# A change to a kernel

A Trainium2 kernel in raw Bass. Each change is traced through the code before it is run; then its result is given, and at the end why.

## The inputs

From the reference program:

~~~python
kernel_name = 'mk_vit_tower_postln_d2_tok_img768_r4_b79022'
~~~

The reference program's inputs, by name, type and shape:

~~~text
x: float32 [32, 3, 96, 96]
L0_tok_W: float32 [768, 192]
L0_tok_b: float32 [192]
L0_tok_positions: float32 [1, 192, 14, 14]
L0_tok_cls_embedding: float32 [1, 1, 192]
L0_attn_qkv_w: float32 [576, 192]
L0_attn_qkv_b: float32 [576]
L0_attn_ln_g: float32 [192]
L0_attn_ln_b: float32 [192]
L0_ffn_ln1_w: float32 [192]
L0_ffn_ln2_w: float32 [192]
L0_ffn_c_attn_w: float32 [576, 192]
L0_ffn_c_proj_w: float32 [192, 192]
L0_ffn_w_g: float32 [8, 192]
L0_ffn_c_fc: float32 [8, 192, 768]
L0_ffn_c_proj_e: float32 [8, 768, 192]
L1_attn_scale: float32 [12]
L1_attn_w_qkv: float32 [576, 192]
L1_attn_w_proj: float32 [192, 192]
L1_attn_b_proj: float32 [192]
L1_ffn_attn_q: float32 [4, 192, 768]
L1_ffn_attn_k: float32 [4, 192, 768]
L1_ffn_attn_v: float32 [4, 192, 768]
L1_ffn_attn_o: float32 [4, 768, 192]
L1_ffn_ffn_wi: float32 [4, 192, 768]
L1_ffn_ffn_wo: float32 [4, 768, 192]
L1_ffn_ln1: float32 [4, 192]
L1_ffn_ln2: float32 [4, 192]
L1_ffn_ln_f: float32 [192]
L1_ffn_rel_emb: float32 [32, 12]
L1_ffn_gate_w: float32 [2, 192, 8]
L1_ffn_moe_w1: float32 [2, 8, 192, 768]
L1_ffn_moe_w2: float32 [2, 8, 768, 192]
~~~

## The kernel

This version passes the check below. Parts that the changes do not touch are left out, as marked.

~~~python
from contextlib import ExitStack
import numpy as np
import concourse.bass as bass
from concourse import mybir
ALU = mybir.AluOpType
ACT = mybir.ActivationFunctionType
AX = mybir.AxisListType
F32 = mybir.dt.float32
BF16 = mybir.dt.bfloat16
I32 = mybir.dt.int32
U32 = mybir.dt.uint32
B, CIN, IMGSZ, PATCH = 32, 3, 96, 16
GRID = IMGSZ // PATCH
NTOK = GRID * GRID + 1
C = 192
KC = C // 2
H = 12
IPG = 3
TG = IPG * NTOK
G = -(-B // IPG)
# ... lines 21 to 24 left out
F = 768
FC = F // 128
E = 8
TOP_K = 2
CAP = TOP_K * T_REAL // E
CAP += CAP % 2
# ... lines 31 to 36 stand in the diff
RSQRT_SEED = 1597463007.0
NEIGH, CAUSAL, DIAG, T5 = 0, 1, 2, 3
NATT = 3 + LAYERS
class Att:
    def __init__(self, a):
        self.a = a
        self.t5 = a >= T5
        self.d = T5_D if self.t5 else SMALL_D
        self.rows = 64 if self.t5 else 32
        self.per_chunk = 128 // self.rows
        self.chunks = H // self.per_chunk
        self.items = self.chunks // 3
        self.proj = a != NEIGH
        self.pe_mask = not self.t5
        self.och = 128 if self.t5 else KC
        self.ochunks = H * self.d // self.och
# ... lines 53 to 64 left out
def ffn_runs(f):
    if f == 0:
        return list(range(E))
    return [-1] + (list(range(E)) if f - 1 in MOE_LAYERS else [])
def is_moe(f):
    return f == 0 or f - 1 in MOE_LAYERS
def att_order(a):
    s = ATTS[a]
    def qkv(g):
        return [[("Q", g, j)] for j in range(s.items)] + [[("K", g, j)] for j in range(s.items)] + \
               [[("V", g, j)] for j in range(s.items)]
    out = []
    if a == 0:
        out += [("TOK", 0), ("TOK", 1)]
    out.append(("A", 0))
    for x in qkv(0):
        out += x
# ... lines 82 to 137 stand in the diff
            key = (st, *step)
            if step[0] in ("TOK", "Q", "K", "V", "OT", "Y", "U"):
                proj[key] = len(proj)
            elif step[0] in ("S", "L", "CNT", "D"):
# ... lines 142 to 159 stand in the diff
R_LNG, R_LNB, R_BPROJ, R_LNF, R_POS, R_TOKB = range(6)
GAIN = {("att", 1): 0, ("ffn", 0): 1}
for _l in range(LAYERS):
    GAIN[("att", T5 + _l)] = 2 + 2 * _l
    GAIN[("ffn", 1 + _l)] = 3 + 2 * _l
NGAIN = 2 + 2 * LAYERS
WG = {0: 0, 2: 1, 4: 2}
QK_SMALL = 4 * 32 * 3
AWB_W = 4 * 2 * QK_SMALL + 2 * C
AWC_W = 2 * 2 * QK_SMALL + 2 * C + 2 * C
AWE_W = 3 * 2 * F
WO_W = FC * C
def tower(nc, patches, tok_w, consts, rows, gains, gates_w, head_scale, bias_src, edge,
          aw_neigh, aw_causal, aw_diag, aw_t5, wo_t5, w1_all, w2_all, out):
    with ExitStack() as ctx:
        def sb(name, shape, dt=F32):
            return ctx.enter_context(nc.sbuf_tensor(name, shape, dt))
        def ps(name, shape):
            return ctx.enter_context(nc.psum_tensor(name, shape, F32))
        def sem(name):
            return ctx.enter_context(nc.semaphore(name))
        x = sb("x", [TG, G, C])
        held = sb("held", [TG, G, C])
        xn = sb("xn", [TG, G, C])
# ... lines 184 to 186 left out
        tokw = sb("tokw", [128, PCH, C])
        const = sb("const", [TG, K_WIDTH])
        row = sb("row", [TG, 6, C])
        gain = sb("gain", [KC, 2, NGAIN])
        gatew = sb("gatew", [KC, 2, 3, E])
        hscale = sb("hscale", [KC, QK_SMALL])
        identb = sb("identb", [TG, TG], BF16)
        maskb = sb("maskb", [TG, 3, 3, TG], BF16)
        relbias = sb("relbias", [TG, H, TG])
        aw = sb("aw", [128, 2, AWE_W])
        wo = sb("wo", [128, 2, WO_W])
        w1 = sb("w1", [KC, FW_RING, 2 * F])
# ... lines 199 to 207 stand in the diff
        hid = sb("hid", [128, 2, FC, 4 * TG])
# ... lines 209 to 219 stand in the diff
        atf = sb("atf", [TG, G, 2])
        gap = sb("gap", [TG, G])
        egap = sb("egap", [TG, G])
        p1 = sb("p1", [TG, G])
        p2 = sb("p2", [TG, G])
        hot1 = sb("hot1", [TG, G, E])
        hot2 = sb("hot2", [TG, G, E])
        both = sb("both", [TG, G, E])
        cnt = sb("cnt", [TG, 2, G, E])
        cw = sb("cw", [TG, G, E])
# ... lines 230 to 233 left out
        ps_pt = ps("ps_pt", [128, 512])
        ps_o = ps("ps_o", [128, 2, 512])
        const_in = sem("const_in")
        patch_in = [sem(f"patch_in{i}") for i in range(PATCH_RING)]
        aw_in = [sem(f"aw_in{i}") for i in range(2)]
# ... lines 239 to 245 stand in the diff
        proj_taken = [sem(f"proj_taken{i}") for i in range(2)]
        score_full = sem("score_full")
        score_taken = [sem(f"score_taken{i}") for i in range(2)]
        shifted = sem("shifted")
        prob_ready = sem("prob_ready")
        pt_full = sem("pt_full")
        pt_taken = sem("pt_taken")
        o_full = sem("o_full")
        o_ready = sem("o_ready")
        gap_ready = sem("gap_ready")
# ... lines 256 to 262 stand in the diff
        band = const[:, K_BAND:K_BAND + TG]
        before_m = const[:, K_BEFORE:K_BEFORE + TG]
        ones_m = const[:, K_ONES:K_ONES + TG]
        iota = const[:, K_IOTA:K_IOTA + G * E].rearrange("p (g e) -> p g e", g=G)
        def aw_part(slot, at, n):
            return aw[:, slot, at:at + 2 * n].rearrange("p (c n) -> p c n", c=2)
        def tokens(g, n=1):
            return slice(g * TG, (g + n) * TG)
        def v_of(a):
            return v64 if ATTS[a].t5 else v16
        def unit(a, g, u):
            return (a * G + g) * 4 + u
        NCONST = 10
        def last_item(table, st):
            return max(n for key, n in table.items() if key[0] == st)
        block = ctx.enter_context(nc.Block())
        @block.sync
        def _(sp):
            for dst, src in ((const[:], consts), (tokw[:], tok_w), (row[:], rows), (gain[:], gains),
                             (gatew[:], gates_w), (hscale[:], head_scale), (relbias[:], bias_src),
                             (xband[KC:KC + 1, 0, 0, :], edge), (xband[KC:KC + 1, 1, 0, :], edge),
                             (onesr[:], consts[0:1, K_ONES:K_ONES + 2])):
                sp.dma_start(dst, src).then_inc(const_in, 16)
            def load_patch(g):
                if g >= PATCH_RING:
                    sp.wait_ge(proj_full, PROJ[(("att", 0), "TOK", g - PATCH_RING)] + 1)
                sp.dma_start(patch[:, g % PATCH_RING, :, :], patches[g]).then_inc(patch_in[g % PATCH_RING], 16)
            def load_aw(a):
                if a >= 2:
                    st = ("att", a - 2)
                    sp.wait_ge(proj_full, last_item(PROJ, st) + 1)
                src = (aw_neigh, aw_causal, aw_diag)[a] if a < T5 else aw_t5[a - T5]
                sp.dma_start(aw[0:src.shape[0], a % 2, 0:src.shape[1]], src).then_inc(aw_in[a % 2], 16)
                if a >= T5:
                    sp.dma_start(wo[:, a % 2, :], wo_t5[a - T5]).then_inc(aw_in[a % 2], 16)
            def load_fw(r):
                s = r % FW_RING
                if r >= FW_RING:
                    f = max(f for f in RUN0 if RUN0[f] <= r - FW_RING)
                    k = r - FW_RING - RUN0[f]
                    sp.wait_ge(score_full, SCORE[(("ffn", f), "D", k, G - 1)] + 1)
                sp.dma_start(w1[:, s, :], w1_all[r]).then_inc(fw_in[s], 16)
                sp.dma_start(w2[:, s, :], w2_all[r]).then_inc(fw_in[s], 16)
            for g in range(PATCH_RING):
                load_patch(g)
            load_aw(0)
            for g in range(PATCH_RING, G):
                load_patch(g)
            load_aw(1)
            for r in range(FW_RING):
                load_fw(r)
            for st in stages():
                if st[0] == "att" and st[1] + 2 < NATT:
                    load_aw(st[1] + 2)
                if st[0] == "ffn":
                    for k in range(len(ffn_runs(st[1]))):
                        if RUN0[st[1]] + k + FW_RING < NRUNS:
# ... lines 320 to 326 stand in the diff
        def _(pe):
            def proj_bank(key):
                n = PROJ[key]
                if n >= 2:
                    pe.wait_ge(proj_taken[n % 2], n // 2)
                return ps_proj[:, n % 2, :]
            def proj_out(key):
                n = PROJ[key]
                pe.wait_ge(proj_taken[n % 2], n // 2 + 1)
            def score_bank(key):
                n = SCORE[key]
                if n >= 2:
                    pe.wait_ge(score_taken[n % 2], n // 2)
# ... lines 340 to 346 stand in the diff
                for c in range(2):
                    last = pe.transpose(ps_turn[0:KC, c * TG:(c + 1) * TG], src[:, g, c * KC:(c + 1) * KC], ident)
                if st == ("att", NEIGH):
                    for c in range(2):
                        last = pe.matmul(ps_turn[0:KC, (2 + c) * TG:(3 + c) * TG], src[:, g, c * KC:(c + 1) * KC],
                                         band, start=True, stop=True)
                last.then_inc(turn_full, 1)
            def att_step(st, step):
                a = st[1]
                s = ATTS[a]
                kind, g = step[0], step[1]
                par = g % 2
                key = (st, *step)
                if kind == "A":
                    turn(st, g)
                elif kind == "TOK":
                    bank = proj_bank(key)
                    pe.wait_ge(patch_in[g % PATCH_RING], 16 * (g // PATCH_RING + 1))
                    for c in range(PCH):
                        last = pe.matmul(bank[0:TG, 0:C], patch[:, g % PATCH_RING, c, :], tokw[:, c, :],
                                         start=(c == 0), stop=(c == PCH - 1))
                    last.then_inc(proj_full, 1)
                elif kind in ("Q", "K"):
                    j = step[2]
                    bank = proj_bank(key)
                    pe.wait_ge(xt_ready, TURNED[(st, "A", g)] + 1)
# ... lines 373 to 378 left out
                    for i in range(3):
                        m = 3 * j + i
                        terms = []
                        for w, banded in parts:
                            for c in range(2):
                                k = KC + 1 if a == NEIGH and c == 0 else KC
                                src = xband[0:k, par, c, :] if banded else xt[0:k, c, tokens(g)]
                                terms.append((w[0:k, c, m * 128:(m + 1) * 128], src))
                        for n, (w, src) in enumerate(terms):
                            last = pe.matmul(bank[:, i * TG:(i + 1) * TG], w, src, start=(n == 0),
                                             stop=(n == len(terms) - 1))
                    last.then_inc(proj_full, 1)
                elif kind == "V":
# ... lines 392 to 394 left out
                    at = (4 if s.t5 or a != NEIGH else 8) * (F if s.t5 else QK_SMALL)
                    w = aw_part(a % 2, at, width)
                    n = width // s.items
                    for c in range(2):
                        k = KC + 1 if a == NEIGH and c == 0 else KC
                        last = pe.matmul(bank[0:TG, 0:n], xt[0:k, c, tokens(g)], w[0:k, c, j * n:(j + 1) * n],
                                         start=(c == 0), stop=(c == 1))
                    last.then_inc(proj_full, 1)
                elif kind == "S":
                    u = step[2]
                    bank = score_bank(key)
                    if u == 0:
                        for what in ("Q", "K", "V"):
                            for j in range(s.items):
# ... lines 409 to 412 left out
                    for i, (c, p) in enumerate(s.heads(u)):
                        last = pe.matmul(bank[0:TG, i * TG:(i + 1) * TG], qt[p:p + s.rows, par, c, :],
                                         kt[p:p + s.rows, par, c, :], start=not s.pe_mask, stop=True,
                                         skip_group_check=True)
                    last.then_inc(score_full, 1)
                elif kind == "PT":
                    u = step[2]
                    n = unit(a, g, u)
                    pe.wait_ge(prob_ready, n + 1)
# ... lines 422 to 428 stand in the diff
                    pe.wait_ge(pt_taken, unit(a, g, u) + 1)
                    if u == 0 and a * G + g:
                        pe.wait_ge(o_ready, a * G + g)
                    v = v_of(a)
# ... lines 433 to 439 stand in the diff
                elif kind == "OT":
                    j = step[2]
                    bank = proj_bank(key)
                    pe.wait_ge(o_ready, a * G + g + 1)
                    n = s.ochunks // s.items
                    for i in range(n):
                        m = j * n + i
                        last = pe.transpose(bank[0:s.och, i * TG:(i + 1) * TG],
                                            o[:, par, m * s.och:(m + 1) * s.och], ident)
                    last.then_inc(proj_full, 1)
                elif kind == "Y":
                    bank = proj_bank(key)
                    for j in range(s.items):
                        proj_out((st, "OT", g, j))
                    if s.t5:
                        w = wo[:, a % 2, :].rearrange("p (c n) -> p c n", c=FC)
                    else:
                        w = aw_part(a % 2, 4 * QK_SMALL + 2 * C, C)
                    for c in range(s.ochunks):
                        last = pe.matmul(bank[0:TG, 0:C], ot[0:s.och, par, c, :], w[0:s.och, c, :],
                                         start=(c == 0), stop=(c == s.ochunks - 1))
                    last.then_inc(proj_full, 1)
            def ffn_step(st, step):
                f = st[1]
                kind = step[0]
# ... lines 465 to 467 left out
                elif kind == "L":
                    g = step[1]
                    bank = score_bank(key)
                    pe.wait_ge(xt_ready, TURNED[(st, "A", g)] + 1)
                    for c in range(2):
                        last = pe.matmul(bank[0:TG, 0:E], xt[0:KC, c, tokens(g)], gatew[:, c, WG[f], :],
                                         start=(c == 0), stop=(c == 1))
                    last.then_inc(score_full, 1)
                elif kind == "CNT":
# ... lines 477 to 479 left out
                    pe.matmul(bank[0:TG, 0:G * E], before_m, rhs, start=True, stop=True)
                    pe.matmul(bank[0:TG, G * E:2 * G * E], ones_m, rhs, start=True, stop=True).then_inc(score_full, 1)
                elif kind == "U":
                    _, k, b, m = step
                    r = RUN0[f] + k
                    slot = r % FW_RING
# ... lines 486 to 494 stand in the diff
                                         start=(c == 0), stop=(c == 1))
                    last.then_inc(proj_full, 1)
                elif kind == "D":
                    _, k, g = step
                    r = RUN0[f] + k
                    slot = r % FW_RING
                    bank = score_bank(key)
                    b = min(g // 4, 2)
                    if g == BLOCKS[b][0]:
                        for m in range(FC - 2, FC):
                            proj_out((st, "U", k, b, m))
                    at = (g - BLOCKS[b][0]) * TG
                    w = w2[:, slot, :].rearrange("p (c n) -> p c n", c=FC)
                    for m in range(FC):
                        last = pe.matmul(bank[0:TG, 0:C], hid[:, (3 * r + b) % 2, m, at:at + TG], w[:, m, :],
                                         start=(m == 0), stop=(m == FC - 1))
                    last.then_inc(score_full, 1)
            pe.wait_ge(const_in, 16 * NCONST)
            pe.wait_ge(setup_done, 1)
# ... lines 514 to 523 left out
        def _(act):
# ... lines 525 to 528 left out
            def turned(st, g):
                n = TURNED[(st, "A", g)]
                act.wait_ge(turn_full, n + 1)
                if st in GAIN:
                    for c in range(2):
                        last = act.activation(xt[0:KC, c, tokens(g)], ps_turn[0:KC, c * TG:(c + 1) * TG], ACT.Copy,
                                              scale=gain[:, c, GAIN[st]:GAIN[st] + 1])
                else:
                    last = act.activation(xt[0:KC, :, tokens(g)],
                                          ps_turn[0:KC, 0:2 * TG].rearrange("p (c n) -> p c n", c=2), ACT.Copy)
                    if st == ("att", NEIGH):
                        last = act.activation(xband[0:KC, g % 2, :, :],
                                              ps_turn[0:KC, 2 * TG:4 * TG].rearrange("p (c n) -> p c n", c=2), ACT.Copy)
                last.then_inc(xt_ready, 1)
            act.wait_ge(const_in, 16 * NCONST)
            act.wait_ge(setup_done, 1)
            gates = 0
            for st in stages():
                for step in order(st):
                    kind = step[0]
                    key = (st, *step)
                    if kind == "A":
                        turned(st, step[1])
                    elif kind in ("Q", "K"):
                        bank, taken = take_proj(key)
                        j = step[2]
# ... lines 555 to 569 stand in the diff
                        act.activation(probt[:, u % 2, :, :], ps_pt[0:TG, 0:3 * TG].rearrange("p (c n) -> p c n", c=3),
                                       ACT.Copy).then_inc(pt_taken, 1)
                    elif kind == "OT":
                        bank, taken = take_proj(key)
                        _, g, j = step
                        s = ATTS[st[1]]
                        n = s.ochunks // s.items
                        act.activation(ot[0:s.och, g % 2, j * n:(j + 1) * n, :],
                                       bank[0:s.och, 0:n * TG].rearrange("p (c n) -> p c n", c=n),
                                       ACT.Copy).then_inc(taken, 1)
                    elif kind == "GATE":
                        gates += 1
                        act.wait_ge(gap_ready, gates)
                        act.activation(egap[:], gap[:], ACT.Exp).then_inc(egap_ready, 1)
                    elif kind == "U":
                        bank, taken = take_proj(key)
                        _, k, b, m = step
                        r = RUN0[st[1]] + k
# ... lines 588 to 593 stand in the diff
            def link(ins):
                steps[0] += 1
                ins.then_inc(dve_step, 1)
                dve.wait_ge(dve_step, steps[0])
# ... lines 598 to 626 stand in the diff
                return ps_proj[:, n % 2, :], proj_taken[n % 2], n // 2 + 1
            def take_score(key):
                n = SCORE[key]
                dve.wait_ge(score_full, n + 1)
                return ps_score[:, n % 2, :], score_taken[n % 2], n // 2 + 1
            def softmax_shift(st, step, t5_units):
# ... lines 633 to 639 stand in the diff
                link(dve.tensor_reduce(negmax[:], scores, AX.X, ALU.max, negate=True))
                ins = dve.tensor_tensor(dst, scores, negmax[:].unsqueeze(2).to_broadcast([TG, 3, TG]), ALU.add)
                if ATTS[a].t5:
                    tell(ins, shifted, unit(a - T5, g, u) + 1)
                else:
                    tell(ins, taken, value)
            def divide(a, g):
# ... lines 647 to 649 left out
                view = ps_o[0:TG, :, 0:n].rearrange("p b (h d) -> p b h d", h=6)
                link(dve.reciprocal(rden[:].rearrange("p (b h) -> p b h", b=2), view[:, :, :, s.d]))
                for b in range(2):
                    ins = dve.tensor_tensor(
                        o[:, g % 2, b * 6 * s.d:(b + 1) * 6 * s.d].rearrange("p (h d) -> p h d", h=6),
                        view[:, b, :, 0:s.d],
                        rden[:, 6 * b:6 * b + 6].unsqueeze(2).to_broadcast([TG, 6, s.d]), ALU.mult)
# ... lines 657 to 675 stand in the diff
                for i in range(3):
                    link(dve.tensor_copy(maskb[:, a, i, :], const[:, at:at + TG]))
            link(dve.tensor_tensor(relbias[:], relbias[:],
                                   const[:, K_BLOCK:K_BLOCK + TG].unsqueeze(1).to_broadcast([TG, H, TG]), ALU.add))
            link(dve.memset(v64[:], 1.0))
# ... lines 681 to 687 stand in the diff
                k = KC + 1 if a == NEIGH else KC
                if a == NEIGH:
                    s = float(SMALL_D) ** -0.5
                    link(dve.tensor_scalar(aw[0:k, 0, 0:n], aw[0:k, 0, 0:n], 1.2 * s, None, ALU.mult))
                    ins = dve.tensor_scalar(aw[0:k, 0, n:2 * n], aw[0:k, 0, n:2 * n], -0.2 * s, None, ALU.mult)
                elif a == CAUSAL:
                    ins = dve.tensor_scalar(aw[0:k, 1, 0:n], aw[0:k, 1, 0:n], float(SMALL_D) ** -0.5, None, ALU.mult)
                else:
                    w = aw_part(0, 0, QK_SMALL)[0:k]
                    ins = dve.tensor_tensor(w, w, hscale[:].unsqueeze(1).to_broadcast([k, 2, QK_SMALL]), ALU.mult)
                tell(ins, aw_scaled, a + 1)
            gates = 0
            for st in stages():
                if st[0] == "att" and st[1] < T5:
                    scale_weights(st[1])
                for step in order(st):
                    kind = step[0]
                    key = (st, *step)
                    if kind == "TOK":
# ... lines 707 to 722 stand in the diff
                    elif kind == "PV" and step[2] == 3:
# ... lines 724 to 749 stand in the diff
                        tell(dve.tensor_copy(logit[:, g, :], bank[0:TG, 0:E]), taken, value)
                        link(dve.max(best[:, g, :], logit[:, g, :]))
                        link(dve.max_index(best_at[:, g, :], best[:, g, :], logit[:, g, :]))
                        if g == G - 1:
                            link(dve.tensor_copy(atf[:], best_at[:, :, 0:2]))
                            for k, hot in enumerate((hot1, hot2)):
                                link(dve.tensor_tensor(hot[:], iota, atf[:, :, k:k + 1].to_broadcast([TG, G, E]),
                                                       ALU.is_equal))
                            if st[1] == 0:
                                tell(dve.tensor_tensor(both[:], hot1[:], hot2[:], ALU.add), hot_ready, 1)
                    elif kind == "CNT":
                        bank, taken, value = take_score(key)
                        tell(dve.tensor_copy(cnt[:].rearrange("p a g e -> p (a g e)"), bank[0:TG, 0:2 * G * E]),
                             taken, value)
# ... lines 764 to 766 left out
                    elif kind == "GATE":
# ... lines 768 to 776 left out
                        if st[1] == 0:
                            link(dve.scalar_tensor_tensor(
                                out=cw[:].rearrange("p g e -> p (g e)"),
                                in0=cnt[:, 0, :, :].rearrange("p g e -> p (g e)"), scalar=float(CAP),
                                in1=cw[:].rearrange("p g e -> p (g e)"), op0=ALU.is_lt, op1=ALU.mult))
                    elif kind == "D":
                        _, k, g = step
                        f = st[1]
                        runs = ffn_runs(f)
                        bank, taken, value = take_score(key)
                        e = runs[k]
                        if e < 0:
                            ins = dve.tensor_tensor(x[:, g, :], bank[0:TG, 0:C], x[:, g, :], ALU.add)
                        else:
                            ins = dve.scalar_tensor_tensor(out=x[:, g, :], in0=bank[0:TG, 0:C],
                                                           scalar=cw[:, g, e:e + 1], in1=x[:, g, :], op0=ALU.mult,
# ... lines 793 to 799 stand in the diff
    z = np.zeros((G * IPG, NTOK, PD), np.float32)
    p = x.reshape(B, CIN, GRID, PATCH, GRID, PATCH).transpose(0, 2, 4, 1, 3, 5).reshape(B, GRID * GRID, PD)
    z[:B, 1:] = p
    patches = z.reshape(G, TG, PCH, 128).transpose(0, 3, 2, 1)
# ... lines 804 to 837 left out
    hs = np.broadcast_to(np.repeat(f["L1_attn_scale"], 32)[None], (KC, QK_SMALL))
# ... lines 839 to 896 left out
~~~

## The check

Each version is built for the chip and then run in the instruction-level simulator with its race detector on. The run must end, and the outputs must be finite and agree with the reference within bounds. A version can fail by a data race, a semaphore race, a deadlock, NaN or inf, wrong values, a read of memory that it has not written, or a refusal by the build. The simulator fills memory that was never written with NaN and refuses most reads of bytes that still belong to an earlier tile.

## Change 1, to the kernel above

~~~diff
--- before.py
+++ after.py
@@ -31,6 +31,7 @@
 LAYERS = 4
 MOE_LAYERS = (1, 3)
 NEG = -1.0e30
+LN_EPS, RMS_EPS = 1e-5, 1e-6
 SMALL_D = C // H
 T5_D = 64
 BLOCKS = [(0, 4), (4, 4), (8, 3)]
@@ -82,56 +83,92 @@
     if a == 0:
         out.append(("TOK", 2))
     out.append(("A", 1))
-    for g in range(G):
-        fill = []
-        if s.proj and g >= 1:
-            fill += [[("OT", g - 1, j)] for j in range(s.items)]
-        if g + 1 < G:
-            fill += qkv(g + 1)
-        if a == 0 and g + 3 < G:
-            fill.append([("TOK", g + 3)])
-        if s.proj and g >= 1:
-            fill.append([("Y", g - 1)])
-        if g + 2 < G:
-            fill.append([("A", g + 2)])
-        main = [[("S", g, 0), ("S", g, 1)], [("PT", g, 0)], [("S", g, 2)], [("PV", g, 0), ("PT", g, 1)],
-                [("S", g, 3)], [("PV", g, 1), ("PT", g, 2)], [("PV", g, 2)], [("PT", g, 3)], [("PV", g, 3)]]
-        gaps = [0, 2, 4, 6, 7]
-        n, k = len(fill), 0
-        for i, m in enumerate(main):
-            out += m
-            if i in gaps:
-                upto = n * (gaps.index(i) + 1) // len(gaps)
-                for x in fill[k:upto]:
-                    out += x
-                k = upto
-    if s.proj:
-        out += [("OT", G - 1, j) for j in range(s.items)] + [("Y", G - 1)]
+    units = 4 * G
+    for n in range(units + 3):
+        g, u = divmod(n, 4)
+        if u == 0:
+            fill = []
+            if s.proj and 2 <= g:
+                fill += [[("OT", g - 2, j)] for j in range(s.items)]
+            if a == 0 and g + 3 < G:
+                fill.append([("TOK", g + 3)])
+            more = qkv(g + 1) if g + 1 < G else []
+            fill += more[:len(more) // 2]
+            if s.proj and 2 <= g:
+                fill.append([("Y", g - 2)])
+            fill += more[len(more) // 2:]
+            if a in (NEIGH, DIAG) and g >= 3:
+                fill.append([("N2", g - 3)])
+            if g + 2 < G:
+                fill.append([("A", g + 2)])
+            count, given, gap = len(fill), 0, 0
+        steps = []
+        if n < units:
+            steps.append([("S", g, u)])
+        if 1 <= n <= units:
+            steps.append([("E", (n - 1) // 4, (n - 1) % 4)])
+        if 2 <= n < units + 2:
+            steps.append([("PT", (n - 2) // 4, (n - 2) % 4)])
+        if 3 <= n:
+            steps.append([("PV", (n - 3) // 4, (n - 3) % 4)])
+        gaps = 4 * len(steps)
+        for x in steps:
+            out += x
+            if x[0][0] == "E":
+                continue
+            gap += 1
+            upto = -(-count * gap // 12)
+            for y in fill[given:upto]:
+                out += y
+            given = max(given, min(upto, count))
+        if u == 3:
+            for y in fill[given:]:
+                out += y
+            given = count
+    for y in fill[given:]:
+        out += y
+    last = [G - 2, G - 1] if s.proj else []
+    if s.proj and ("Y", G - 2) in out:
+        last = [G - 1]
+    for g in last:
+        out += [("OT", g, j) for j in range(s.items)] + [("Y", g)]
+    if a in (NEIGH, DIAG):
+        out += [("N2", g) for g in range(G) if ("N2", g) not in out]
     return out
 def ffn_order(f):
     out = []
-    for g in range(G):
-        out.append(("A", g))
-        if is_moe(f):
-            out.append(("L", g))
-    if f == 0:
-        out.append(("CNT",))
-    if is_moe(f):
-        out.append(("GATE",))
     runs = ffn_runs(f)
-    blocks = [(k, b) for k in range(len(runs)) for b in range(len(BLOCKS))]
     before = []
-    for k, b in blocks:
-        for m in range(FC):
-            out.append(("U", k, b, m))
-            if m and before:
-                out.append(before.pop(0))
-        before = [("D", k, g) for g in range(BLOCKS[b][0], sum(BLOCKS[b]))]
-    return out + before
+    for k in range(len(runs)):
+        for b, (g0, n) in enumerate(BLOCKS):
+            if k == 0 and not (f == 0 and b == 2):
+                for g in range(g0, g0 + n):
+                    out.append(("A", g))
+                    if f == 0:
+                        out.append(("L", g))
+            if f == 0 and (k, b) == (0, 1):
+                out += [("U", k, b, m) for m in range(FC)]
+                for g in range(BLOCKS[2][0], G):
+                    out += [("A", g), ("L", g)]
+                out += [("CNT",), ("GATE",)] + before
+                before = [("D", k, g) for g in range(g0, g0 + n)]
+                continue
+            for m in range(FC):
+                out.append(("U", k, b, m))
+                if m and before:
+                    out.append(before.pop(0))
+            out += before
+            before = [("D", k, g) for g in range(g0, g0 + n)]
+            if f and is_moe(f) and (k, b) == (0, 2):
+                out += [("L", g) for g in range(G)] + [("GATE",)]
+    out += before
+    if f == LAYERS:
+        out += [("N2", g) for g in range(G)]
+    return out
 def order(stage):
     return att_order(stage[1]) if stage[0] == "att" else ffn_order(stage[1])
 def numbered():
-    proj, score, turned, ready = {}, {}, {}, {}
+    proj, score, turned, ready, norms = {}, {}, {}, {}, {}
     every = stages()
     for st, after in zip(every, every[1:] + [None]):
         for step in order(st):
@@ -142,18 +179,19 @@
                 score[key] = len(score)
             elif step[0] == "A":
                 turned[key] = len(turned)
-            if step[0] == "TOK":
-                ready[(st, step[1])] = len(ready)
-            elif after and (step[0] == "Y" or (st == ("att", NEIGH) and step[0] == "PV" and step[2] == 3)
-                            or (step[0] == "D" and step[1] == len(ffn_runs(st[1])) - 1)):
-                ready[(after, step[2] if step[0] == "D" else step[1])] = len(ready)
-    return proj, score, turned, ready
-PROJ, SCORE, TURNED, READY = numbered()
+            if step[0] in ("TOK", "Y", "N2") or (st == ("att", NEIGH) and step[0] == "PV" and step[2] == 3) \
+                    or (step[0] == "D" and step[1] == len(ffn_runs(st[1])) - 1):
+                g = step[2] if step[0] == "D" else step[1]
+                norms[(st, step[0], g)] = len(norms)
+                ready[(st if step[0] == "TOK" else after, g)] = len(norms) - 1
+    return proj, score, turned, ready, norms
+PROJ, SCORE, TURNED, READY, NORMS = numbered()
+NORM_RING = 6
 RUN0 = {0: 0}
 for _f in range(LAYERS):
     RUN0[_f + 1] = RUN0[_f] + len(ffn_runs(_f))
 NRUNS = RUN0[LAYERS] + len(ffn_runs(LAYERS))
-FW_RING = 3
+FW_RING = 2
 PATCH_RING = 3
 K_IDENT, K_BAND, K_BLOCK, K_CAUSAL, K_DIAG, K_BEFORE, K_ONES, K_IOTA = [TG * i for i in range(8)]
 K_WIDTH = 7 * TG + G * E
@@ -199,9 +237,9 @@
         w2 = sb("w2", [128, FW_RING, FC * C])
         qt = sb("qt", [128, 2, 6, TG])
         kt = sb("kt", [128, 2, 6, TG])
-        v64 = sb("v64", [TG, 2, H, T5_D + 1])
-        v16 = sb("v16", [TG, 2, H, SMALL_D + 1])
-        prob = sb("prob", [TG, 2, 3, TG])
+        v64 = sb("v64", [TG, 3, H, T5_D + 1])
+        v16 = sb("v16", [TG, 3, H, SMALL_D + 1])
+        prob = sb("prob", [TG, 3, 3, TG])
         probt = sb("probt", [TG, 2, 3, TG])
         o = sb("o", [TG, 2, F])
         ot = sb("ot", [128, 2, 6, TG])
@@ -209,11 +247,11 @@
         negmax = sb("negmax", [TG, 3])
         rden = sb("rden", [TG, H])
         stat = sb("stat", [TG, 6])
-        mv = sb("mv", [TG, 2])
-        var = sb("var", [TG, 1])
-        rs = sb("rs", [TG, 1])
-        tmp = sb("tmp", [TG, 1])
-        wide = sb("wide", [TG, C])
+        mv = sb("mv", [TG, NORM_RING, 2])
+        var = sb("var", [TG, NORM_RING])
+        rs = sb("rs", [TG, NORM_RING])
+        tmp = sb("tmp", [TG, 2])
+        wide = sb("wide", [TG, NORM_RING, C])
         logit = sb("logit", [TG, G, E])
         best = sb("best", [TG, G, 8])
         best_at = sb("best_at", [TG, G, 8], U32)
@@ -239,7 +277,9 @@
         fw_in = [sem(f"fw_in{i}") for i in range(FW_RING)]
         setup_done = sem("setup_done")
         aw_scaled = sem("aw_scaled")
-        xn_ready = sem("xn_ready")
+        stats_ready = sem("stats_ready")
+        norm_done = sem("norm_done")
+        pool_step = sem("pool_step")
         turn_full = sem("turn_full")
         xt_ready = sem("xt_ready")
         proj_full = sem("proj_full")
@@ -256,7 +296,6 @@
         egap_ready = sem("egap_ready")
         hot_ready = sem("hot_ready")
         gate_ready = sem("gate_ready")
-        out_ready = sem("out_ready")
         out_done = sem("out_done")
         dve_step = sem("dve_step")
         ident = const[:, K_IDENT:K_IDENT + TG]
@@ -320,7 +359,7 @@
                             load_fw(RUN0[st[1]] + k + FW_RING)
             for g in range(G):
                 n = min(TG, T_REAL - g * TG)
-                sp.wait_ge(out_ready, g + 1)
+                sp.wait_ge(norm_done, READY[(None, g)] + 1)
                 sp.dma_start(out[g * TG:g * TG + n, :], xn[0:n, g, :]).then_inc(out_done, 16)
             sp.wait_ge(out_done, 16 * G)
         @block.tensor
@@ -340,7 +379,7 @@
                 return ps_score[:, n % 2, :]
             def turn(st, g):
                 n = TURNED[(st, "A", g)]
-                pe.wait_ge(xn_ready, READY[(st, g)] + 1)
+                pe.wait_ge(norm_done, READY[(st, g)] + 1)
                 if n:
                     pe.wait_ge(xt_ready, n)
                 src = x if st == ("att", DIAG) else xn
@@ -422,7 +461,7 @@
                     if n:
                         pe.wait_ge(pt_taken, n)
                     for i in range(3):
-                        last = pe.transpose(ps_pt[0:TG, i * TG:(i + 1) * TG], prob[:, u % 2, i, :], ident)
+                        last = pe.transpose(ps_pt[0:TG, i * TG:(i + 1) * TG], prob[:, n % 3, i, :], ident)
                     last.then_inc(pt_full, 1)
                 elif kind == "PV":
                     u = step[2]
@@ -433,7 +472,7 @@
                     for i, (c, p) in enumerate(s.heads(u)):
                         h = s.head(c, p)
                         at = (h % 6) * (s.d + 1)
-                        last = pe.matmul(ps_o[0:TG, h // 6, at:at + s.d + 1], probt[:, u % 2, i, :], v[:, par, h, :],
+                        last = pe.matmul(ps_o[0:TG, h // 6, at:at + s.d + 1], probt[:, u % 2, i, :], v[:, (a * G + g) % 3, h, :],
                                          start=True, stop=True, skip_group_check=True)
                     if u == 3:
                         last.then_inc(o_full, 1)
@@ -486,9 +525,9 @@
                     bank = proj_bank(key)
                     if m == 0 and b == 0:
                         pe.wait_ge(fw_in[slot], 32 * (r // FW_RING + 1))
-                        if k == 0:
-                            pe.wait_ge(xt_ready, TURNED[(st, "A", G - 1)] + 1)
                     g0, n = BLOCKS[b]
+                    if m == 0 and k == 0:
+                        pe.wait_ge(xt_ready, TURNED[(st, "A", g0 + n - 1)] + 1)
                     w = w1[:, slot, :].rearrange("p (c n) -> p c n", c=2)
                     for c in range(2):
                         last = pe.matmul(bank[:, 0:n * TG], w[:, c, m * 128:(m + 1) * 128], xt[0:KC, c, tokens(g0, n)],
@@ -555,15 +594,15 @@
                         dst = qt if kind == "Q" else kt
                         act.activation(dst[:, step[1] % 2, 3 * j:3 * j + 3, :],
                                        bank[:, 0:3 * TG].rearrange("p (c n) -> p c n", c=3), ACT.Copy).then_inc(taken, 1)
-                    elif kind == "S":
+                    elif kind == "E":
                         _, g, u = step
                         a = st[1]
-                        n = SCORE[key]
+                        n = SCORE[(st, "S", g, u)]
                         if ATTS[a].t5:
                             act.wait_ge(shifted, unit(a - T5, g, u) + 1)
                         else:
                             act.wait_ge(score_taken[n % 2], n // 2 + 1)
-                        act.activation(prob[:, u % 2, :, :], prob[:, u % 2, :, :], ACT.Exp).then_inc(prob_ready, 1)
+                        act.activation(prob[:, unit(a, g, u) % 3, :, :], prob[:, unit(a, g, u) % 3, :, :], ACT.Exp).then_inc(prob_ready, 1)
                     elif kind == "PT":
                         _, g, u = step
                         act.wait_ge(pt_full, unit(st[1], g, u) + 1)
@@ -588,6 +627,54 @@
                         n = BLOCKS[b][1] * TG
                         func = ACT.Relu if ffn_runs(st[1])[k] < 0 else ACT.Gelu
                         act.activation(hid[:, (3 * r + b) % 2, m, 0:n], bank[:, 0:n], func).then_inc(taken, 1)
+        @block.gpsimd
+        def _(pool):
+            steps = [0]
+            def link(ins):
+                steps[0] += 1
+                ins.then_inc(pool_step, 1)
+                pool.wait_ge(pool_step, steps[0])
+            pool.wait_ge(const_in, 16 * NCONST)
+            pool.wait_ge(setup_done, 1)
+            for (st, kind, g), n in NORMS.items():
+                m = n % NORM_RING
+                v, r, t = var[:, m:m + 1], rs[:, m:m + 1], tmp[:, 0:1]
+                pool.wait_ge(stats_ready, n + 1)
+                for _ in range(3):
+                    link(pool.tensor_tensor(t, r, r, ALU.mult))
+                    link(pool.tensor_tensor(t, t, v, ALU.mult))
+                    link(pool.tensor_scalar(t, t, -0.5, 1.5, ALU.mult, ALU.add))
+                    link(pool.tensor_tensor(r, r, t, ALU.mult))
+                mean, xg, xng = mv[:, m, 0:1], x[:, g, :], xn[:, g, :]
+                def centred(dst, src):
+                    return pool.tensor_scalar(dst, src, mean, r, ALU.subtract, ALU.mult)
+                def scaled(dst, src):
+                    return pool.tensor_scalar(dst, src, r, None, ALU.mult)
+                if kind == "TOK":
+                    link(centred(xng, xg))
+                    link(pool.tensor_tensor(xng, xng, row[:, R_LNG, :], ALU.mult))
+                    last = pool.tensor_tensor(xng, xng, row[:, R_LNB, :], ALU.add)
+                elif kind == "N2":
+                    if st == ("att", NEIGH):
+                        last = centred(xng, xg)
+                    elif st == ("att", DIAG):
+                        last = scaled(xng, xg)
+                    else:
+                        last = centred(xng, held[:, g, :])
+                elif st in (("att", NEIGH), ("att", DIAG)):
+                    link(centred(xg, wide[:, m, :]))
+                    last = pool.tensor_copy(held[:, g, :], xg)
+                elif st == ("ffn", 0):
+                    last = centred(xg, wide[:, m, :])
+                elif st == ("att", CAUSAL):
+                    last = centred(xng, xg)
+                elif st == ("ffn", LAYERS):
+                    link(scaled(xng, xg))
+                    link(pool.tensor_tensor(xng, xng, row[:, R_LNF, :], ALU.mult))
+                    last = pool.tensor_tensor(held[:, g, :], held[:, g, :], xng, ALU.add)
+                else:
+                    last = scaled(xng, xg)
+                last.then_inc(norm_done, 1)
         @block.vector
         def _(dve):
             steps = [0]
@@ -598,29 +685,25 @@
             def tell(ins, which, value):
                 ins.then_inc(which, 1)
                 dve.wait_ge(which, value)
-            def stats(src):
+            def start_norm(key, src, rms, eps):
+                n = NORMS[key]
+                m = n % NORM_RING
+                if rms is None:
+                    rms = False
                 link(dve.bn_stats(stat[:], src))
-                link(dve.bn_aggr(mv[:], stat[:]))
-            def rsqrt(eps):
-                link(dve.tensor_scalar(var[:], var[:], eps, None, ALU.add))
-                link(dve.tensor_scalar(rs[:].bitcast(I32), var[:].bitcast(I32), -0.5, RSQRT_SEED, ALU.mult, ALU.add))
-                for _ in range(3):
-                    link(dve.tensor_tensor(tmp[:], rs[:], rs[:], ALU.mult))
-                    link(dve.scalar_tensor_tensor(out=tmp[:], in0=tmp[:], scalar=-0.5, in1=var[:], op0=ALU.mult,
-                                                  op1=ALU.mult))
-                    link(dve.scalar_tensor_tensor(out=rs[:], in0=tmp[:], scalar=1.5, in1=rs[:], op0=ALU.add,
-                                                  op1=ALU.mult))
-            def layer_norm(dst, src, eps=1e-5):
-                stats(src)
-                link(dve.tensor_copy(var[:], mv[:, 1:2]))
-                rsqrt(eps)
-                return dve.tensor_scalar(dst, src, mv[:, 0:1], rs[:], ALU.subtract, ALU.mult)
-            def rms_norm(dst, src, eps=1e-6):
-                stats(src)
-                link(dve.scalar_tensor_tensor(out=var[:], in0=mv[:, 0:1], scalar=mv[:, 0:1], in1=mv[:, 1:2],
-                                              op0=ALU.mult, op1=ALU.add))
-                rsqrt(eps)
-                return dve.tensor_scalar(dst, src, rs[:], None, ALU.mult)
+                link(dve.bn_aggr(mv[:, m, :], stat[:]))
+                v, r = var[:, m:m + 1], rs[:, m:m + 1]
+                if rms:
+                    link(dve.scalar_tensor_tensor(out=mv[:, m, 1:2], in0=mv[:, m, 0:1], scalar=mv[:, m, 0:1],
+                                                  in1=mv[:, m, 1:2], op0=ALU.mult, op1=ALU.add))
+                link(dve.tensor_scalar(v, mv[:, m, 1:2], eps, None, ALU.add))
+                tell(dve.tensor_scalar(r.bitcast(I32), v.bitcast(I32), -0.5, RSQRT_SEED, ALU.mult, ALU.add),
+                     stats_ready, n + 1)
+            def norm_slot(key):
+                n = NORMS[key]
+                if n >= NORM_RING:
+                    dve.wait_ge(norm_done, n - NORM_RING + 1)
+                return n % NORM_RING
             def take_proj(key):
                 n = PROJ[key]
                 dve.wait_ge(proj_full, n + 1)
@@ -633,7 +716,7 @@
                 a, (_, g, u) = st[1], step
                 bank, taken, value = take_score((st, *step))
                 scores = bank[0:TG, 0:3 * TG].rearrange("p (h k) -> p h k", h=3)
-                dst = prob[:, u % 2, :, :]
+                dst = prob[:, unit(a, g, u) % 3, :, :]
                 if ATTS[a].t5:
                     tell(dve.tensor_tensor(dst, scores, relbias[:, 3 * u:3 * u + 3, :], ALU.add), taken, value)
                     scores = dst
@@ -657,19 +740,6 @@
                     if b == 0:
                         link(ins)
                 tell(ins, o_ready, a * G + g + 1)
-            def turn_number(st, g):
-                return READY[(st, g)] + 1
-            def after_ffn(f, g):
-                if f == 0:
-                    link(dve.tensor_tensor(wide[:], held[:, g, :], x[:, g, :], ALU.add))
-                    tell(layer_norm(x[:, g, :], wide[:]), xn_ready, turn_number(("att", DIAG), g))
-                elif f < LAYERS:
-                    tell(rms_norm(xn[:, g, :], x[:, g, :]), xn_ready, turn_number(("att", T5 + f), g))
-                else:
-                    link(rms_norm(wide[:], x[:, g, :]))
-                    link(dve.tensor_tensor(wide[:], wide[:], row[:, R_LNF, :], ALU.mult))
-                    link(dve.tensor_tensor(wide[:], wide[:], held[:, g, :], ALU.add))
-                    tell(layer_norm(xn[:, g, :], wide[:]), out_ready, g + 1)
             dve.wait_ge(const_in, 16 * NCONST)
             link(dve.tensor_copy(identb[:], ident))
             for a, at in enumerate((K_BLOCK, K_CAUSAL, K_DIAG)):
@@ -681,7 +751,7 @@
             link(dve.memset(v16[:], 1.0))
             link(dve.memset(xt[KC:KC + 1, 0, :], 1.0))
             link(dve.tensor_tensor(row[:, R_POS, :], row[:, R_POS, :], row[:, R_TOKB, :], ALU.add))
-            tell(dve.memset(tmp[:], 0.0), setup_done, 1)
+            tell(dve.memset(rden[:], 0.0), setup_done, 1)
             def scale_weights(a):
                 dve.wait_ge(aw_in[a % 2], 16 * (a // 2 + 1))
                 n = 2 * QK_SMALL
@@ -707,16 +777,14 @@
                         g = step[1]
                         bank, taken, value = take_proj(key)
                         tell(dve.tensor_tensor(x[:, g, :], bank[0:TG, 0:C], row[:, R_POS, :], ALU.add), taken, value)
-                        link(layer_norm(xn[:, g, :], x[:, g, :]))
-                        link(dve.tensor_tensor(xn[:, g, :], xn[:, g, :], row[:, R_LNG, :], ALU.mult))
-                        tell(dve.tensor_tensor(xn[:, g, :], xn[:, g, :], row[:, R_LNB, :], ALU.add),
-                             xn_ready, turn_number(st, g))
+                        norm_slot((st, "TOK", g))
+                        start_norm((st, "TOK", g), x[:, g, :], False, LN_EPS)
                     elif kind == "V":
                         _, g, j = step
                         bank, taken, value = take_proj(key)
                         s = ATTS[st[1]]
                         hs = H // s.items
-                        tell(dve.tensor_copy(v_of(st[1])[:, g % 2, j * hs:(j + 1) * hs, 0:s.d],
+                        tell(dve.tensor_copy(v_of(st[1])[:, (st[1] * G + g) % 3, j * hs:(j + 1) * hs, 0:s.d],
                                              bank[0:TG, 0:hs * s.d].rearrange("p (h d) -> p h d", h=hs)), taken, value)
                     elif kind == "S":
                         softmax_shift(st, step, 0)
@@ -724,26 +792,30 @@
                         g = step[1]
                         divide(st[1], g)
                         if st[1] == NEIGH:
-                            link(dve.tensor_tensor(wide[:], o[:, g % 2, 0:C], x[:, g, :], ALU.add))
-                            link(layer_norm(x[:, g, :], wide[:]))
-                            link(dve.tensor_copy(held[:, g, :], x[:, g, :]))
-                            tell(layer_norm(xn[:, g, :], x[:, g, :]), xn_ready, turn_number(("att", CAUSAL), g))
+                            m = norm_slot((st, "PV", g))
+                            link(dve.tensor_tensor(wide[:, m, :], o[:, g % 2, 0:C], x[:, g, :], ALU.add))
+                            start_norm((st, "PV", g), wide[:, m, :], False, LN_EPS)
                     elif kind == "Y":
                         g, a = step[1], st[1]
                         bank, taken, value = take_proj(key)
                         y = bank[0:TG, 0:C]
+                        m = norm_slot((st, "Y", g))
                         if a == DIAG:
-                            tell(dve.scalar_tensor_tensor(out=wide[:], in0=x[:, g, :], scalar=2.0, in1=y, op0=ALU.mult,
-                                                          op1=ALU.add), taken, value)
-                            link(dve.tensor_tensor(wide[:], wide[:], row[:, R_BPROJ, :], ALU.add))
-                            link(layer_norm(x[:, g, :], wide[:]))
-                            link(dve.tensor_copy(held[:, g, :], x[:, g, :]))
-                            tell(rms_norm(xn[:, g, :], x[:, g, :]), xn_ready, turn_number(("att", T5), g))
+                            tell(dve.scalar_tensor_tensor(out=wide[:, m, :], in0=x[:, g, :], scalar=2.0, in1=y,
+                                                          op0=ALU.mult, op1=ALU.add), taken, value)
+                            link(dve.tensor_tensor(wide[:, m, :], wide[:, m, :], row[:, R_BPROJ, :], ALU.add))
+                            start_norm((st, "Y", g), wide[:, m, :], False, LN_EPS)
                         else:
                             tell(dve.tensor_tensor(x[:, g, :], y, x[:, g, :], ALU.add), taken, value)
-                            norm = layer_norm if a == CAUSAL else rms_norm
-                            f = 0 if a == CAUSAL else a - T5 + 1
-                            tell(norm(xn[:, g, :], x[:, g, :]), xn_ready, turn_number(("ffn", f), g))
+                            start_norm((st, "Y", g), x[:, g, :], a >= T5, RMS_EPS if a >= T5 else LN_EPS)
+                    elif kind == "N2":
+                        g = step[1]
+                        before = "PV" if st == ("att", NEIGH) else "Y" if st[0] == "att" else "D"
+                        dve.wait_ge(norm_done, NORMS[(st, before, g)] + 1)
+                        norm_slot((st, "N2", g))
+                        rms = st == ("att", DIAG)
+                        src = held[:, g, :] if st[0] == "ffn" else x[:, g, :]
+                        start_norm((st, "N2", g), src, rms, RMS_EPS if rms else LN_EPS)
                     elif kind == "L":
                         g = step[1]
                         bank, taken, value = take_score(key)
@@ -793,7 +865,12 @@
                                                            op1=ALU.add)
                         tell(ins, taken, value)
                         if k == len(runs) - 1:
-                            after_ffn(f, g)
+                            m = norm_slot((st, "D", g))
+                            if f == 0:
+                                link(dve.tensor_tensor(wide[:, m, :], held[:, g, :], x[:, g, :], ALU.add))
+                                start_norm((st, "D", g), wide[:, m, :], False, LN_EPS)
+                            else:
+                                start_norm((st, "D", g), x[:, g, :], True, RMS_EPS)
 def lay_out(inp):
     f = {k: np.asarray(v) for k, v in inp.items()}
     x = f["x"]
~~~

### Trace

1. The hunks, in order.
 - Adds `LN_EPS, RMS_EPS`.
 - `att_order` becomes a unit pipeline over n with S(n), E(n-1), PT(n-2), PV(n-3), plus N2 steps. `ffn_order` interleaves A, L, U, D.
 - `numbered` adds NORMS; `NORM_RING` is 6; `FW_RING` goes 3 to 2.
 - `v64`, `v16`, `prob` get three slots; `mv`, `var`, `rs`, `wide` get six.
 - `stats_ready`, `norm_done`, `pool_step` replace `xn_ready`, `out_ready`.
 - SP and PE wait on `norm_done`; `prob` and `v` indices change; U waits on `xt_ready` per block.
 - ACT's exp moves to "E". A gpsimd block runs Newton steps and normalisation. DVE only starts norms.

2. Space in bytes per partition. `wide` +3840, `v64` +3120, `v16` +816, `prob` +1332, small rings about +100. The FFN ring falls by 6144 + 4608 = 10752. The total shrinks.

3. Attention order by hand, G=11, units=44. n=0: S0. n=1: S1, E0. n=2: S2, E1, PT0. n=3: S3, E2, PT1, PV0, then the flush at u==3. S(g+1,0) at n=4g+4 therefore follows all of Q, K, V of g+1. Tail: n=44 has E43, PT42, PV41; n=45 has PT43, PV42; n=46 has PV43. The g=11 fill holds OT(9), Y(9) and N2(8) where applicable; `last` becomes [10]. Each step appears once.

4. Can DVE overwrite `prob[:, n%3]` before PE transposes unit n-3? DVE waits `score_full` for S(n). PT(n-3) sits at pipeline step n-1, ahead of S(n) on PE. The Trainium skill's TensorE page says matmuls start and complete in program order. PT(n-3) itself waited `prob_ready`, so the exp is covered too. Closed by `dve.wait_ge(score_full, n + 1)`.

5. `probt[:, u % 2]`: ACT writes unit n after `pt_full` n+1. PV(n-2) is at pipeline step n+1, PT(n) at n+2, so the reader is finished. `ps_pt` is guarded by `pe.wait_ge(pt_taken, n)`.

6. V slots `(a*G+g)%3`: V(g+1) is copied in g's fill, from n=4g. The slot's former holder is g-2, whose last PV is at n=4g-2, earlier on PE. PV(g-1,3) at n=4g+2 uses a different slot. Stage a+1 continues the same count with all old PVs done. The ones column comes from both full memsets.

7. `qt`/`kt` by parity: Q(g+1) starts after S(g-1,3) at 4g-1. `o[g%2]`: OT(g-2) lies in g's fill, ended by n=4g+3, while divide(g) follows PV(g,3) at 4g+6. OT(g-2) needs `o_ready` from divide(g-2), at 4g-2, earlier. `ot` slots are a whole period apart. `ps_o`: PV(g,0) at 4g+3 follows divide(g-1) at 4g+2, with the wait `o_ready, a*G+g`. `xband`: A(g+2) follows Q(g), K(g). All hold.

8. Does E wait correctly? Non-T5 waits `score_taken[n % 2]` at `n // 2 + 1` with n = SCORE of S; that value is produced only by unit n, since PE's bank wait chains n+2 after n. T5 uses `shifted`, rising by one per unit. E always follows its S in the common order, so no cycle.

9. FFN, f=0: A,L 0..3; U(0,0,*); A,L 4..7; U(0,1,*); A,L 8..10; CNT; GATE; D(0,0..3); then U(0,2,*) with D(0,4..7). `hid`: blocks 0 and 1 fill slots 0 and 1; U(0,2,0) reuses slot 0 only after D(0,3). Later blocks pop five Ds during m=1..5, at most four exist. D with `cw` follows GATE. For a MoE f>0, run 0 uses e=-1 and needs no `cw`; L and GATE come before run 1. U waits for A at the end of its own block: g 3, 7, 10, all earlier. D's two `proj_out` waits name consecutive PROJ numbers, so both parities are covered.

10. `FW_RING` 2: load r waits for the last D of r-2, and is issued by SP at run r-2. The `fw_in` target is 32*(r//2+1), and each slot has one pair in flight. Run r+1 is already queued, so waiting on run r does not block it. `load_aw(a+2)` waits for stage a's last projection, which SP meets in stage order. No cycle.

11. NORMS numbering and DVE's walk both follow `order(st)`, so `stats_ready` n+1 matches Pool's dictionary order. Does a slot get reused early? Norm 6 waits `norm_done` 1, meaning norm 0 finished; norm n waits n-5. `wide[:, m, :]` is written only after `norm_slot`. Every `start_norm` has a preceding `norm_slot`. READY: N2 overwrites PV/Y/D of the same (after, g), so the last norm is awaited; SP uses `READY[(None, g)]`.

12. Pool against itself: the skill warns that consecutive Pool instructions are no barrier between cores. Each dependent pair goes through `link`, which waits `pool_step`. The unwaited `last` reads mean, `r` or rows, while the next norm first writes `tmp`, which `last` does not touch. `tmp` is written before read, so dropping its memset is harmless. No Pool operand is in PSUM; shapes are [TG,1] and [TG,C].

13. Pool against DVE on `x` and `held`. TOK: Pool reads x[g]; DVE only reads it at PV; Pool writes it after `stats_ready`. CAUSAL Y: DVE writes x[g]; Pool's N2 read ended before `norm_done`, which PE's A(g) waited for, and Y's `proj_full` carries that to DVE. FFN D has the same chain through A and U. DIAG Y reads Pool's x via A, Q and Y. `held` in ffn 0 is read by DVE, which waited `norm_done` in NEIGH's N2. Final stage: Pool adds into `held`, DVE waits for the D norm before its N2 statistics. `xn[g]` is rewritten only after PE's A(g), carried by PE completion and `stats_ready`.

14. Values: Newton becomes r*(1.5 - 0.5*r²*v), the same formula. LN keeps the mean; RMS forms mean²+var in `mv` and scales without the mean. Branches per stage match the removed code: NEIGH LN+LN, DIAG LN+RMS, CAUSAL LN, T5 RMS, last LN after the weighted add. Epsilons match too.

15. Removed blocks: `out_ready` and `xn_ready` have replacements at each printed use. Printed fragments show no fall-through problem for N2 on PE or ACT; the PE dispatch lines are left out. Forecast: no fault met. The riskiest new access is DVE's write of `prob[:, n%3]` without a direct wait on PT, closed by `score_full` following PT(n-3) on PE; next is Pool's shared `x`, closed by the `norm_done` chain.

Verdict before the run: it passes the check (chance of passing: 86 in 100).

### Result

The version passed the check.

## Why change 1 passed

A near version deadlocked:

~~~text
DeadlockException: Deadlock detected!
simulate(): machine quiescent with 67 timeline(s) still parked — deadlock:
  core 0 I-13416: parked on SemWait { wait: SyncWait { sync_type: semaphore, id: 115, ant_name: Some("proj_full"), wait_mode: sem_ge_imm, wait_value: Some(100), wait_reg: None }, receive_overhead_ns: 8 }
  core 0 I-17425: parked on SemWait { wait: SyncWait { sync_type: semaphore, id: 110, ant_name: Some("stats_ready"), wait_mode: sem_ge_imm, wait_value: Some(45), wait_reg: None }, receive_overhead_ns: 35 }
[cut]
~~~

From that version to this one:

~~~diff
--- before.py
+++ after.py
@@ -526,7 +526,7 @@
                     if m == 0 and b == 0:
                         pe.wait_ge(fw_in[slot], 32 * (r // FW_RING + 1))
-                        if k == 0:
-                            pe.wait_ge(xt_ready, TURNED[(st, "A", G - 1)] + 1)
                     g0, n = BLOCKS[b]
+                    if m == 0 and k == 0:
+                        pe.wait_ge(xt_ready, TURNED[(st, "A", g0 + n - 1)] + 1)
                     w = w1[:, slot, :].rearrange("p (c n) -> p c n", c=2)
                     for c in range(2):
~~~

The easiest place to break is the first FFN projection. `ffn_order` now puts only A of groups 0 to 3 before U(0,0,*). PE runs one in-order program, so U may wait only for turns already issued. `pe.wait_ge(xt_ready, TURNED[(st, "A", g0 + n - 1)] + 1)` does so, asking for groups 3, 7 and 10 in turn. For ffn 0 the first value is 22+3+1 = 26.

The near version kept `TURNED[(st, "A", G - 1)] + 1`, which is 33, on block 0. Only 26 turns can then have been issued. The other seven stand behind that wait on the same engine, so it never ends.

The message fits by count. Projections before ffn 0 number 11 TOK + 33 Q/K/V, then 55 in CAUSAL, 99 in all. `proj_full` 100 is therefore the first U. Norms before it number 11+11+11+11 = 44, so `stats_ready` 45 is Pool waiting for ffn 0's first D norm. The visible lines name the victims; PE's own `xt_ready` wait is likely in the cut part. The rule comes from the code: a wait must not need an increment that depends on a later instruction of the waiting engine.

The trace in hindsight. Step 9 decided it: it placed A of each block before that block's U and checked groups 3, 7 and 10, which is exactly what the near version lacked. Step 15 ranked the `prob` slot and Pool's shared `x` as riskiest instead; both closures hold. Step 7 leans on the left-out start of `divide`, where the `o_full` wait must stand, and step 15 on the left-out PE dispatch. The result settles those doubts for the simulator only; a chip run is not run.

To carry over. When a reorder splits a batch of producers into blocks interleaved with consumers on the same engine, check that each consumer's wait value counts only producers already issued before it.
